# A change to a kernel

A Trainium2 kernel in Tile for eight cores. Each change is traced through the code before it is run; then its result is given, and at the end why.

## The inputs

From the reference program:

~~~python
kernel_name = 'mk_recurrent_d1_jaxref_r8_4da4af'
~~~

The reference program's inputs, by name, type and shape, before any split over the cores:

~~~text
L0_attn_x: bfloat16 [8, 512, 128]
L0_attn_Wkqv: bfloat16 [4, 128, 384]
L0_attn_Wm1: bfloat16 [4, 128, 256]
L0_attn_bm1: bfloat16 [4, 256]
L0_attn_Wm2: bfloat16 [4, 128, 128]
L0_attn_bm2: bfloat16 [4, 128]
L0_attn_gn_g: bfloat16 [4, 128]
L0_attn_gn_b: bfloat16 [4, 128]
L0_attn_Wf1: bfloat16 [4, 128, 256]
L0_attn_bf1: bfloat16 [4, 256]
L0_attn_Wf2: bfloat16 [4, 256, 128]
L0_attn_bf2: bfloat16 [4, 128]
L0_attn_ln_g: bfloat16 [4, 128]
L0_attn_ln_b: bfloat16 [4, 128]
L0_ffn_gate_w: bfloat16 [128, 8]
L0_ffn_w1: bfloat16 [8, 128, 512]
L0_ffn_b1: bfloat16 [8, 512]
L0_ffn_w2: bfloat16 [8, 512, 128]
L0_ffn_b2: bfloat16 [8, 128]
~~~

## The kernel

This version passes the check below.

~~~python
import numpy as np
import ml_dtypes
import concourse.bass as bass
import concourse.tile as tile
from concourse import mybir
from contextlib import ExitStack
BF = mybir.dt.bfloat16
FH = mybir.dt.float16
F32 = mybir.dt.float32
AF = mybir.ActivationFunctionType
OP = mybir.AluOpType
AX = mybir.AxisListType
L, S, D, NT, E = 4, 512, 128, 4, 8
ZS = 1.0 / 256.0
PS = 1.0 / 256.0
def input_shard_spec():
    return {"L0_attn_x": (("core_a", "core_b", "hbm"), None, None)}
def kernel(tc: tile.TileContext, ins: dict, outs: list) -> None:
    nc = tc.nc
    out = outs[0]
    V, A, P, T = nc.vector, nc.scalar, nc.gpsimd, nc.tensor
    eye = np.eye(128, dtype=np.float32)
    one = np.ones((128, 128), np.float32)
    tok = np.arange(512, dtype=np.float32).reshape(4, 128).T
    rn_np = (1.0 + np.sqrt(tok)) * np.sqrt(128.0) * ZS
    desc_np = np.tile(np.arange(8, 0, -1, dtype=np.float32)[None, :], (128, 4))
    cf_np = np.concatenate([rn_np, np.full((128, 4), -0.5), np.full((128, 4), 1e-5), desc_np], 1).astype(np.float32)
    blob = np.concatenate(
        [
            eye.astype(ml_dtypes.bfloat16).view(np.uint16),
            eye.astype(np.float16).view(np.uint16),
            (np.triu(one) * ZS).astype(np.float16).view(np.uint16),
            np.ascontiguousarray(cf_np).view(np.uint16),
        ],
        1,
    )
    c_d = nc.inline_tensor(np.ascontiguousarray(blob).view(np.float32), name="c_d")
    EPSM = float(1e-5 * PS * PS)
    with ExitStack() as es:
        cp = es.enter_context(tc.sbuf_pool(name="const", bufs=1))
        wk = es.enter_context(tc.sbuf_pool(name="work", bufs=2))
        sm = es.enter_context(tc.sbuf_pool(name="small", bufs=4))
        dr = es.enter_context(tc.tile_pool(name="dr", bufs=1, space=bass.MemoryType.DRAM))
        ps = es.enter_context(tc.psum_pool(name="ps", bufs=5))
        pm = es.enter_context(tc.psum_pool(name="pm", bufs=3))
        def pst(shape, dt=F32, name="c"):
            return ps.tile(shape, dt, tag="c", name=name)
        def pmt(shape, dt=F32, name="m"):
            return pm.tile(shape, dt, tag="m", name=name)
        X = cp.tile([128, 4, 128], BF, name="X")
        x_d = ins["L0_attn_x"][0]
        nc.sync.dma_start(out=X[:], in_=x_d.rearrange("(t p) d -> p t d", p=128))
        cst = cp.tile([128, blob.shape[1] // 2], F32, name="cst")
        nc.sync.dma_start(out=cst[:], in_=c_d[:])
        wkqv = [cp.tile([128, n, 384], BF, name=f"wkqv{n}") for n in (1, L - 1)]
        wm1 = [cp.tile([128, n, 256], BF, name=f"wm1{n}") for n in (1, L - 1)]
        wkqv_d = ins["L0_attn_Wkqv"].rearrange("l d f -> d l f")
        wm1_d = ins["L0_attn_Wm1"].rearrange("l d f -> d l f")
        nc.sync.dma_start(out=wkqv[0][:], in_=wkqv_d[:, 0:1, :])
        nc.sync.dma_start(out=wm1[0][:], in_=wm1_d[:, 0:1, :])
        R = cp.tile([128, 128], BF, name="R")
        rows, NR = {}, 32
        names = ["L0_attn_gn_g", "L0_attn_gn_b", "L0_attn_bf2", "L0_attn_ln_g", "L0_attn_ln_b", "L0_attn_bm2"]
        def param_rows(nms, eng):
            for nm in nms:
                r = 8 + 4 * names.index(nm)
                eng.dma_start(out=R[r : r + 4, :], in_=ins[nm][:, :])
                rows[nm] = r
        param_rows(names[3:], nc.sync)
        gw = cp.tile([128, 8], BF, name="gw")
        nc.sync.dma_start(out=gw[:], in_=ins["L0_ffn_gate_w"][:, :])
        XP = cp.tile([128, 4, 128], BF, name="XP")
        nc.sync.dma_start(out=XP[:], in_=x_d.rearrange("(p k) d -> p k d", k=4))
        bm2r = cp.tile([1, L, 128], BF, name="bm2r")
        nc.sync.dma_start(out=bm2r[:], in_=ins["L0_attn_bm2"][:, :].unsqueeze(0))
        bf1r = cp.tile([1, L, 256], BF, name="bf1r")
        nc.sync.dma_start(out=bf1r[:], in_=ins["L0_attn_bf1"][:, :].unsqueeze(0))
        wm2 = cp.tile([128, L, 128], BF, name="wm2")
        nc.sync.dma_start(out=wm2[:], in_=ins["L0_attn_Wm2"].rearrange("l d f -> d l f"))
        wf1 = cp.tile([128, L, 256], BF, name="wf1")
        nc.sync.dma_start(out=wf1[:], in_=ins["L0_attn_Wf1"].rearrange("l d f -> d l f"))
        wf2 = cp.tile([128, L, 2, 128], BF, name="wf2")
        nc.sync.dma_start(out=wf2[:], in_=ins["L0_attn_Wf2"].rearrange("l (h p) d -> p l h d", p=128))
        lgB = cp.tile([128, L, 128], BF, name="lgB")
        nc.sync.dma_start(out=lgB[:], in_=ins["L0_attn_ln_g"][:, :].partition_broadcast(128))
        lbB = cp.tile([128, L, 128], BF, name="lbB")
        nc.sync.dma_start(out=lbB[:], in_=ins["L0_attn_ln_b"][:, :].partition_broadcast(128))
        nc.sync.dma_start(out=wkqv[1][:], in_=wkqv_d[:, 1:L, :])
        nc.sync.dma_start(out=wm1[1][:], in_=wm1_d[:, 1:L, :])
        w1 = cp.tile([128, E, 128, 4], BF, name="w1")
        nc.sync.dma_start(out=w1[:].rearrange("p e f c -> p e (f c)"), in_=ins["L0_ffn_w1"].rearrange("e d f -> d e f"))
        w2 = cp.tile([128, E, 4, 128], BF, name="w2")
        nc.sync.dma_start(out=w2[:].rearrange("p e c d -> p e (c d)"), in_=ins["L0_ffn_w2"].rearrange("e (p c) d -> p e (c d)", p=128))
        b1r = cp.tile([8, 128, 4], BF, name="b1r")
        b2r = cp.tile([8, 128], BF, name="b2r")
        nc.sync.dma_start(out=b1r[:].rearrange("e f c -> e (f c)"), in_=ins["L0_ffn_b1"][:, :])
        nc.sync.dma_start(out=b2r[:], in_=ins["L0_ffn_b2"][:, :])
        identb = cst[:, 0:64].bitcast(BF)
        ident, upper = cst[:, 64:128].bitcast(FH), cst[:, 128:192].bitcast(FH)
        cf = cst[:, 192:236]
        rn, nhalf, epst = cf[:, 0:4], cf[:, 4:8], cf[:, 8:12]
        desc = cf[:, 12:44].rearrange("p (t e) -> p t e", e=8)
        onesb = cp.tile([128, 128], BF, name="onesb")
        invN = cp.tile([128, 128], BF, name="invN")
        inv128 = cp.tile([128, 128], BF, name="inv128")
        cent = cp.tile([128, 128], FH, name="cent")
        ones1_t = cp.tile([1, 256], FH, name="ones1")
        epsc_t = cp.tile([1, 1], FH, name="epsc")
        ones1, epsc = ones1_t[:], epsc_t[:]
        first = len(nc.cur_bb.bb.instructions)
        es.enter_context(nc.allow_low_precision(reason="rounded for the ones matmul either way"))
        V.memset(epsc, float(np.sqrt(128 * 1e-5)))
        warm = cp.tile([1, 1], FH, name="warm")
        A.activation(out=warm[:], in_=epsc, func=AF.Gelu)
        V.memset(ones1, 1.0)
        V.memset(onesb[:], 1.0)
        V.memset(invN[:], 1.0 / 65536.0)
        V.memset(inv128[:], 1.0 / 128.0)
        P.dma_start(out=R[0:8, :], in_=ins["L0_attn_bm1"].rearrange("l (h d) -> (l h) d", d=128))
        param_rows(names[:3], P)
        def rsqrt(dst, src, n):
            P.tensor_tensor(out=dst, in0=src, in1=nhalf[:, 0:n], op=OP.pow)
        jobs, clock, banks = [], [0], [0]
        class Job:
            def __init__(self, stages, deps=(), rel=None):
                self.stages, self.deps, self.rel = stages, list(deps), rel
                self.at, self.last, self.eng = 0, -1, None
                jobs.append(self)
            def step(self, budget):
                eng, cost, fn = self.stages[self.at]
                if budget is not None:
                    if budget.get(eng, 0) < 0.5 * cost:
                        return False
                    if self.at and self.eng != eng and self.last == clock[0]:
                        return False
                    if not self.at:
                        if any(d.at < len(d.stages) or d.last == clock[0] for d in self.deps):
                            return False
                        if self.rel is not None and banks[0] >= 3:
                            return False
                    budget[eng] -= cost
                if not self.at and self.rel is not None:
                    banks[0] += 1
                fn()
                if self.at == self.rel:
                    banks[0] -= 1
                self.last, self.eng = clock[0], eng
                self.at += 1
                return True
        def fill(**budget):
            clock[0] += 1
            for jb in list(jobs):
                while jb.at < len(jb.stages) and jb.step(budget):
                    pass
                if jb.at == len(jb.stages):
                    jobs.remove(jb)
        def flush():
            while jobs:
                jb = jobs.pop(0)
                while jb.at < len(jb.stages):
                    jb.step(None)
        PT = cp.tile([128, 32], F32, name="PT")
        bmA = cp.tile([128, L], F32, name="bmA")
        bmG = cp.tile([128, L], F32, name="bmG")
        def params():
            pt_ps = pmt([128, 64], BF, "pt_ps")
            T.transpose(pt_ps[:, 0:NR], R[0:NR, :], identb[0:NR, 0:NR])
            V.tensor_copy(out=PT[:, 0:NR], in_=pt_ps[:, 0:NR])
            V.tensor_scalar(out=bmG[:], in0=PT[:, 1:8:2], scalar1=0.5, scalar2=None, op0=OP.mult)
            V.tensor_scalar(out=bmA[:], in0=PT[:, 0:8:2], scalar1=PS, scalar2=None, op0=OP.mult)
        def par(nm, i):
            return PT[:, rows[nm] + i : rows[nm] + i + 1]
        AT, W1f, W2h, Wbar, Wf2c, bfr, gbb, b2c = ([None] * L for _ in range(8))
        tmp = {}
        def prep_a(l):
            def t(i):
                def f():
                    if i == 0:
                        tmp["tpw", l] = pmt([128, 3, 128], BF, "tpw")
                    T.transpose(tmp["tpw", l][:, i, :], wkqv[l > 0][:, max(l - 1, 0), i * 128 : (i + 1) * 128], identb)
                return f
            def ev():
                tmp["wT", l] = wk.tile([128, 3, 128], BF, name="wT")
                A.activation(out=tmp["wT", l][:], in_=tmp["tpw", l][:], func=AF.Copy)
            def f1():
                tmp["fold", l] = pmt([128, 384], F32, "fold")
                wT = tmp["wT", l]
                T.matmul(tmp["fold", l][:, 0:128], lhsT=wT[:, 1, :], rhs=wT[:, 0, :], start=True, stop=True)
            def f2():
                T.matmul(tmp["fold", l][:, 128:384], lhsT=tmp["wT", l][:, 2, :], rhs=wm1[l > 0][:, max(l - 1, 0), :], start=True, stop=True)
            def ev2():
                fw = cp.tile([128, 384], FH, name=f"fw{l}")
                A.activation(out=fw[:], in_=tmp["fold", l][:], func=AF.Copy)
                AT[l], W1f[l] = fw[:, 0:128], fw[:, 128:384]
            return [("T", 0.1, t(0)), ("T", 0.1, t(1)), ("T", 0.1, t(2)), ("A", 0.37, ev), ("T", 0.1, f1), ("T", 0.2, f2), ("A", 0.37, ev2)]
        def prep_b1(l):
            def h2_():
                h2 = W2h[l] = cp.tile([128, 128], BF, name=f"w2h{l}")
                ws = tmp["ws", l] = cp.tile([128, 1], F32, name=f"ws{l}")
                A.activation(out=h2[:], in_=wm2[:, l, :], func=AF.Copy, scale=0.5, accum_out=ws[:])
            def wb_():
                wb = Wbar[l] = cp.tile([128, 128], BF, name=f"wb{l}")
                A.activation(out=wb[:], in_=invN[:], func=AF.Copy, scale=tmp["ws", l][:])
            return [("A", 0.25, h2_), ("A", 0.25, wb_)]
        def prep_c(l):
            def cc_():
                cc = b2c[l] = cp.tile([128, 2], BF, name=f"b2c{l}")
                V.tensor_copy(out=cc[:, 0:1], in_=par("L0_attn_bf2", l))
                V.tensor_scalar(out=cc[:, 1:2], in0=par("L0_attn_bm2", l), scalar1=PS, scalar2=None, op0=OP.mult)
                g = gbb[l] = cp.tile([128, 1], F32, name=f"gbb{l}")
                V.tensor_tensor(out=g[:], in0=par("L0_attn_gn_b", l), in1=par("L0_attn_bf2", l), op=OP.add)
            def bp_():
                tmp["bp", l] = pmt([1, 256], F32, "bp")
                T.matmul(tmp["bp", l][:], lhsT=b2c[l][:, 0:1], rhs=wf1[:, l, :], start=True, stop=True)
            def br_():
                br = bfr[l] = cp.tile([1, 256], FH, name=f"bfr{l}")
                V.tensor_tensor(out=br[:], in0=bf1r[:, l, :], in1=tmp["bp", l][:], op=OP.subtract)
            return [("V", 0.2, cc_), ("T", 0.25, bp_), ("V", 0.34, br_)]
        def prep_b2(l):
            def rs_(h):
                def f():
                    if h == 0:
                        tmp["rs", l] = cp.tile([128, 2], F32, name=f"rs{l}")
                    junk = wk.tile([128, 128], BF, name="junk")
                    A.activation(out=junk[:], in_=wf2[:, l, h, :], func=AF.Copy, scale=-1.0 / 128, accum_out=tmp["rs", l][:, h : h + 1])
                return f
            def wc_(h):
                def f():
                    if h == 0:
                        Wf2c[l] = cp.tile([128, 2, 128], FH, name=f"wf2c{l}")
                    A.activation(out=Wf2c[l][:, h, :], in_=wf2[:, l, h, :], func=AF.Identity, bias=tmp["rs", l][:, h : h + 1])
                return f
            return [("A", 0.25, rs_(0)), ("A", 0.25, rs_(1)), ("A", 0.25, wc_(0)), ("A", 0.25, wc_(1))]
        def now(stages):
            for _, _, f in stages:
                f()
        b2s = cp.tile([1, L, 128], BF, name="b2s")
        def stats(x, name, ts):
            m = cp.tile([128, len(ts), 2], F32, name=f"mv{name}")
            sts = [sm.tile([128, 6], F32, name="st0") for _ in ts]
            for k, t in enumerate(ts):
                V.bn_stats(out=sts[k][:], in_=x[:, t, :])
            for k, t in enumerate(ts):
                V.bn_aggr(out=m[:, k, :], in_=sts[k][:])
            v = sm.tile([128, 4], F32, name="ve0")[:, 0 : len(ts)]
            V.tensor_tensor(out=v, in0=m[:, :, 1], in1=epst[:, 0 : len(ts)], op=OP.add)
            r = cp.tile([128, len(ts)], F32, name=f"rstd{name}")
            rsqrt(r[:], v, len(ts))
            return m, r
        def new_h(eng):
            h = wk.tile([128, 4, 132], FH, name="htok")
            eng.memset(h[:, :, 128:129], 1.0)
            return h
        now(prep_a(0))
        htok = new_h(V)
        xnT = cp.tile([128, 512], FH, name="xnT")
        mr = [stats(X, f"a{hf}", (2 * hf, 2 * hf + 1)) for hf in range(2)]
        V.tensor_scalar(out=cent[:], in0=ident, scalar1=-1.0 / 128.0, scalar2=None, op0=OP.add)
        for hf in range(2):
            mv0, rstd0 = mr[hf]
            tp = pst([128, 2, 128], FH, "tp")
            for k in range(2):
                t = 2 * hf + k
                V.tensor_scalar(out=htok[:, t, 0:128], in0=X[:, t, :], scalar1=mv0[:, k, 0:1], scalar2=rstd0[:, k : k + 1], op0=OP.subtract, op1=OP.mult)
                T.transpose(tp[:, k, :], htok[:, t, 0:128], ident)
            A.activation(out=xnT[:, hf * 256 : hf * 256 + 256], in_=tp[:].rearrange("p t d -> p (t d)"), func=AF.Copy)
        mvp, rstdp = stats(XP, "p", (0, 1, 2, 3))
        xT = cp.tile([128, 512], BF, name="xT")
        xnP = cp.tile([128, 512], FH, name="xnP")
        lg = cp.tile([128, 4, 8], F32, name="lg")
        dd = cp.tile([128, 4, 8], F32, name="dd")
        m8 = cp.tile([128, 4, 8], F32, name="m8")
        sel = cp.tile([128, 4, 8], F32, name="sel")
        selb = cp.tile([128, 8, 4], BF, name="selb")
        sT32 = cp.tile([32, 128], BF, name="sT32")
        sd = dr.tile([8, 512], BF, name="sd")
        selB = cp.tile([128, 8, 512], BF, name="selB")
        sel8 = cp.tile([8, 512], BF, name="sel8")
        te = cp.tile([128, 4, 8], F32, name="te")
        dn = cp.tile([128, 4, 8], F32, name="dn")
        cw = cp.tile([128, 4], F32, name="cw")
        hcw = cp.tile([128, 4], F32, name="hcw")
        xm = cp.tile([128, 8, 512], FH, name="xm")
        hm = cp.tile([128, 4, 512], FH, name="hm")
        yacc = cp.tile([128, 4, 128], F32, name="yacc")
        ff = cp.tile([128, 4, 128], F32, name="ff")
        gg = cp.tile([128, 4, 128], F32, name="gg")
        G1 = cp.tile([128, 4, 128], F32, name="G1")
        X1 = cp.tile([128, 4, 128], F32, name="X1")
        B4 = [128, 4, 8]
        def route_t():
            xp = tmp["xp"] = pmt([128, 4, 128], BF, "xp")
            for t in range(4):
                T.transpose(xp[:, t, :], XP[:, t, :], identb)
        def route_x():
            A.activation(out=xT[:], in_=tmp["xp"][:].rearrange("p t d -> p (t d)"), func=AF.Copy)
        def route_l():
            lp = tmp["lp"] = pmt([128, 5, 8], F32, "lp")
            for t in range(4):
                T.matmul(lp[:, t, :], lhsT=xT[:, t * 128 : (t + 1) * 128], rhs=gw[:], start=True, stop=True)
            T.matmul(lp[:, 4, :], lhsT=onesb[:], rhs=gw[:], start=True, stop=True)
        def route_g():
            lp = tmp["lp"]
            gsum = sm.tile([128, 8], F32, name="gsum")
            V.tensor_copy(out=gsum[:], in_=lp[:, 4, :])
            nm = sm.tile([128, 4], F32, name="nm")
            V.tensor_scalar(out=nm[:], in0=mvp[:, :, 0], scalar1=-1.0, scalar2=None, op0=OP.mult)
            for t in range(4):
                V.scalar_tensor_tensor(out=lg[:, t, :], in0=gsum[:], scalar=nm[:, t : t + 1], in1=lp[:, t, :], op0=OP.mult, op1=OP.add)
        def route_m():
            lm = sm.tile([128, 4], F32, name="lm")
            V.tensor_reduce(out=lm[:], in_=lg[:], axis=AX.X, op=OP.max)
            V.tensor_tensor(out=dd[:], in0=lg[:], in1=lm[:].unsqueeze(2).to_broadcast(B4), op=OP.subtract)
            V.scalar_tensor_tensor(out=m8[:], in0=dd[:], scalar=0.0, in1=desc, op0=OP.is_ge, op1=OP.mult)
            fm = sm.tile([128, 4], F32, name="fm")
            V.tensor_reduce(out=fm[:], in_=m8[:], axis=AX.X, op=OP.max)
            V.tensor_tensor(out=selb[:].rearrange("p e t -> p t e"), in0=m8[:], in1=fm[:].unsqueeze(2).to_broadcast(B4), op=OP.is_equal)
            V.tensor_tensor(out=sel[:], in0=m8[:], in1=fm[:].unsqueeze(2).to_broadcast(B4), op=OP.is_equal)
        def route_s():
            tmp["sp_"] = pmt([32, 128], BF, "sp_")
            T.transpose(tmp["sp_"][:], selb[:].rearrange("p e t -> p (e t)"), identb)
        def route_d():
            V.tensor_copy(out=sT32[:], in_=tmp["sp_"][:])
            nc.sync.dma_start(out=sd[:, :].rearrange("e (t p) -> (e t) p", p=128), in_=sT32[:])
            nc.sync.dma_start(out=selB[:], in_=sd[:, :].partition_broadcast(128))
            nc.sync.dma_start(out=sel8[:], in_=sd[:, :])
            V.tensor_tensor(out=dd[:], in0=dd[:], in1=rstdp[:].unsqueeze(2).to_broadcast(B4), op=OP.mult)
        def route_e():
            A.activation(out=te[:], in_=dd[:], func=AF.Tanh, scale=0.5)
        def route_w():
            V.tensor_scalar(out=dn[:], in0=te[:], scalar1=-1.0, scalar2=1.0, op0=OP.mult, op1=OP.add)
            V.reciprocal(out=dn[:], in_=dn[:])
            V.scalar_tensor_tensor(out=dn[:], in0=te[:], scalar=1.0, in1=dn[:], op0=OP.add, op1=OP.mult)
            V.tensor_reduce(out=cw[:], in_=dn[:], axis=AX.X, op=OP.add)
            V.reciprocal(out=cw[:], in_=cw[:])
            V.tensor_scalar(out=hcw[:], in0=cw[:], scalar1=0.5, scalar2=None, op0=OP.mult)
        def route_p():
            A.activation(out=xnP[:].rearrange("d (k p) -> d k p", k=4), in_=xnT[:].rearrange("d (p k) -> d k p", k=4), func=AF.Copy)
        def moe_xm(e):
            eng, key, cost = (V, "V", 0.34) if e < 4 else (P, "P", 1.1)
            return [(key, cost, lambda: eng.tensor_tensor(out=xm[:, e, :], in0=xnP[:], in1=selB[:, e, :], op=OP.mult))]
        def moe_w1(c, hf):
            sl = slice(hf * 256, hf * 256 + 256)
            k = ("hp", c, hf)
            def mm(e):
                def f():
                    if e < 0:
                        tmp[k] = pmt([128, 256], F32, "hp")
                        T.matmul(tmp[k][:], lhsT=b1r[:, :, c], rhs=sel8[:, sl], start=True, stop=False)
                    else:
                        T.matmul(tmp[k][:], lhsT=w1[:, e, :, c], rhs=xm[:, e, sl], start=False, stop=(e == E - 1))
                return f
            ev = lambda: A.activation(out=hm[:, c, sl], in_=tmp[k][:], func=AF.Gelu)
            return [("T", 0.12, mm(e)) for e in range(-1, E)] + [("A", 0.27, ev)]
        def moe_w2(e, hf):
            ts = slice(2 * hf, 2 * hf + 2)
            key = ("yp", e, hf)
            def mm(k, c):
                def f():
                    t = 2 * hf + k
                    if (k, c) == (0, 0):
                        tmp[key] = pmt([128, 2, 128], F32, "yp")
                    T.matmul(tmp[key][:, k, :], lhsT=hm[:, c, t * 128 : (t + 1) * 128], rhs=w2[:, e, c, :], start=(c == 0), stop=(c == 3))
                return f
            def ev():
                if e == 0:
                    V.tensor_copy(out=yacc[:, ts, :], in_=tmp[key][:])
                else:
                    V.copy_predicated(yacc[:, ts, :], sel[:, ts, e].unsqueeze(2).to_broadcast([128, 2, 128]).bitcast(mybir.dt.uint32), tmp[key][:])
            return [("T", 0.06, mm(k, c)) for k in range(2) for c in range(4)] + [("V", 0.34, ev)]
        def moe_end(t):
            key = ("e", t)
            def b():
                tmp[key] = pmt([128, 128], F32, "bp2")
                T.matmul(tmp[key][:], lhsT=sel8[:, t * 128 : (t + 1) * 128], rhs=b2r[:], start=True, stop=True)
            def f():
                V.tensor_tensor(out=ff[:, t, :], in0=yacc[:, t, :], in1=tmp[key][:], op=OP.add)
            def th():
                tmp["tg", t] = cp.tile([128, 128], F32, name=f"tg{t}")
                A.activation(out=tmp["tg", t][:], in_=ff[:, t, :], func=AF.Tanh, scale=hcw[:, t : t + 1])
            def g1():
                V.tensor_scalar(out=ff[:, t, :], in0=ff[:, t, :], scalar1=hcw[:, t : t + 1], scalar2=None, op0=OP.mult)
            def g2():
                V.scalar_tensor_tensor(out=gg[:, t, :], in0=tmp["tg", t][:], scalar=1.0, in1=ff[:, t, :], op0=OP.add, op1=OP.mult)
            def p1():
                P.tensor_tensor(out=G1[:, t, :], in0=gg[:, t, :], in1=lgB[:, L - 1, :], op=OP.mult)
            def p2():
                P.tensor_tensor(out=X1[:, t, :], in0=gg[:, t, :], in1=lbB[:, L - 1, :], op=OP.mult)
            def p3():
                P.tensor_tensor(out=X1[:, t, :], in0=X1[:, t, :], in1=XP[:, t, :], op=OP.add)
            return [("T", 0.1, b), ("V", 0.2, f), ("A", 0.3, th), ("V", 0.2, g1), ("V", 0.2, g2), ("P", 0.38, p1), ("P", 0.38, p2), ("P", 0.38, p3)]
        def queue_jobs():
            Job([("V", 0.8, route_w)])
            def prep(l):
                preps[l] = [Job(prep_a(l), rel=6), Job(prep_b1(l)), Job(prep_c(l), rel=2), Job(prep_b2(l))]
            prep(1)
        def queue_moe():
            jx = [Job(moe_xm(e)) for e in range(E)]
            preps[2] = [Job(prep_a(2), rel=6), Job(prep_b1(2)), Job(prep_c(2), rel=2), Job(prep_b2(2))]
            j1 = [[Job(moe_w1(c, hf), deps=jx, rel=9) for c in range(4)] for hf in range(2)]
            preps[3] = [Job(prep_a(3), rel=6), Job(prep_b1(3)), Job(prep_c(3), rel=2), Job(prep_b2(3))]
            for hf in range(2):
                j2 = [Job(moe_w2(e, hf), deps=j1[hf], rel=8) for e in range(E)]
                for t in (2 * hf, 2 * hf + 1):
                    Job(moe_end(t), deps=j2, rel=1)
        fin, preps = {}, {}
        def evac(eng, dst, src):
            if eng is A:
                A.activation(out=dst, in_=src, func=AF.Copy)
            else:
                V.tensor_copy(out=dst, in_=src)
        def layer(l, hT, htok):
            last = l == L - 1
            for jb in preps.get(l, ()):
                while jb.at < len(jb.stages):
                    jb.step(None)
            HS = [slice(0, 256), slice(256, 512)]
            TS = [slice(t * 128, t * 128 + 128) for t in range(4)]
            qT = wk.tile([128, 512], FH, name="qT")
            for hf in range(2):
                qp = pst([128, 256], F32, "qp")
                T.matmul(qp[:], lhsT=AT[l], rhs=hT[:, HS[hf]], start=True, stop=True)
                evac(A if hf == 0 else V, qT[:, HS[hf]], qp[:])
            Hp = pst([128, 3, 129], F32, "Hp")
            Hs = wk.tile([128, 3, 132], FH, name="Hs")
            sT = wk.tile([128, 4, 128], FH, name="sT")
            zs = wk.tile([128, 4, 128], FH, name="zs")
            rT = wk.tile([128, 512], FH, name="rT")
            hb = wk.tile([128, 512], FH, name="hb")
            def gram(c, t):
                T.matmul(Hp[:, c, :], lhsT=htok[:, t, 0:128], rhs=htok[:, t, 0:129], start=(t == 0), stop=(t == c))
            def score(hf):
                sp = pst([128, 2, 128], F32, "sp")
                for k in range(2):
                    t = 2 * hf + k
                    T.matmul(sp[:, k, :], lhsT=hT[:, TS[t]], rhs=qT[:, TS[t]], start=True, stop=True)
                V.tensor_tensor(out=sT[:, 2 * hf : 2 * hf + 2, :], in0=sp[:], in1=upper.unsqueeze(1).to_broadcast([128, 2, 128]), op=OP.mult)
            for c, t in ((0, 0), (1, 0), (1, 1), (2, 0), (2, 1)):
                gram(c, t)
            score(0)
            gram(2, 2)
            A.activation(out=Hs[:, :, 0:129], in_=Hp[:], func=AF.Copy, scale=ZS)
            score(1)
            if l == 0:
                route_t()
                params()
                pc0 = prep_c(0)
                now(pc0[:1])
                V.tensor_scalar(out=b2s[:], in0=bm2r[:], scalar1=PS, scalar2=None, op0=OP.mult)
                route_x()
            else:
                fill(T=0.4, A=0.5)
            for hf in range(2):
                P.tensor_scalar(out=hb[:, HS[hf]], in0=hT[:, HS[hf]], scalar1=gbb[l][:], scalar2=None, op0=OP.add)
            tq = pst([128, 4], F32, "tq")
            def zmm(o, t, c0, c1):
                if t:
                    T.matmul(o, lhsT=qT[:, TS[t]], rhs=Hs[:, t - 1, c0:c1], start=True, stop=False)
                T.matmul(o, lhsT=sT[:, t, :], rhs=htok[:, t, c0:c1], start=(t == 0), stop=True)
            def zmain(hf):
                zp = pst([128, 2, 128], F32, "zp")
                for k in range(2):
                    zmm(zp[:, k, :], 2 * hf + k, 0, 128)
                evac(A, zs[:, 2 * hf : 2 * hf + 2, :], zp[:])
            zmm(tq[:, 0:1], 0, 128, 129)
            zmm(tq[:, 1:2], 1, 128, 129)
            zmain(0)
            zmm(tq[:, 2:3], 2, 128, 129)
            zmm(tq[:, 3:4], 3, 128, 129)
            zmain(1)
            if l:
                fill(T=0.6, A=0.3)
            c1_ = sm.tile([128, 4], F32, name="c1")
            V.tensor_tensor(out=c1_[:], in0=tq[:], in1=rn, op=OP.max)
            cc = sm.tile([128, 4], F32, name="cc")
            V.scalar_tensor_tensor(out=cc[:], in0=tq[:], scalar=-1.0, in1=c1_[:], op0=OP.mult, op1=OP.max)
            rc = sm.tile([128, 4], F32, name="rc")
            V.reciprocal(out=rc[:], in_=cc[:])
            for hf in range(2):
                rp = pst([128, 2, 128], F32, "rp")
                for k in range(2):
                    t = 2 * hf + k
                    dg = wk.tile([128, 128], FH, name="dg", bufs=4)
                    V.tensor_scalar(out=dg[:], in0=ident, scalar1=rc[:, t : t + 1], scalar2=None, op0=OP.mult)
                    T.matmul(rp[:, k, :], lhsT=zs[:, t, :], rhs=dg[:], start=True, stop=True)
                evac(A if hf == 0 else V, rT[:, HS[hf]], rp[:].rearrange("p k i -> p (k i)"))
            if l == 0:
                now(prep_b1(0))
                route_l()
                route_g()
            else:
                fill(T=0.6, V=0.34, P=4.0)
            pp = wk.tile([128, 512], FH, name="pp")
            pab = sm.tile([128, 2], BF, name="pab")
            eab = sm.tile([128, 2], BF, name="eab")
            gps, aps, mps = [], [], []
            for hf in range(2):
                for lst, h in ((gps, 1), (aps, 0)):
                    o = pst([128, 256], F32, "ga")
                    T.matmul(o[:], lhsT=W1f[l][:, h * 128 : h * 128 + 128], rhs=rT[:, HS[hf]], start=True, stop=True)
                    lst.append(o)
                th = wk.tile([128, 256], FH, name="th")
                A.activation(out=th[:], in_=gps[hf][:], func=AF.Tanh, bias=bmG[:, l : l + 1], scale=0.5)
                ab = wk.tile([128, 256], FH, name="ab")
                A.activation(out=ab[:], in_=aps[hf][:], func=AF.Identity, bias=bmA[:, l : l + 1], scale=PS)
                w = wk.tile([128, 256], FH, name="w")
                V.scalar_tensor_tensor(out=w[:], in0=gps[hf][:], scalar=PT[:, 2 * l + 1 : 2 * l + 2], in1=ab[:], op0=OP.add, op1=OP.mult)
                V.scalar_tensor_tensor(out=pp[:, HS[hf]], in0=th[:], scalar=1.0, in1=w[:], op0=OP.add, op1=OP.mult, accum_out=pab[:, hf : hf + 1])
            if l:
                fill(T=1.0, A=0.5)
            mm = None
            for hf in range(2):
                mp = pst([128, 256], F32, "mp")
                T.matmul(mp[:], lhsT=b2s[:, l, :], rhs=ones1, start=True, stop=False)
                mps.append(mp)
            mm = pst([128, 2], F32, "mm")
            T.matmul(mm[:, 0:1], lhsT=inv128[:], rhs=b2c[l][:, 1:2], start=True, stop=False)
            for hf in range(2):
                mp = mps[hf]
                T.matmul(mp[:], lhsT=W2h[l][:], rhs=pp[:, HS[hf]], start=False, stop=True)
                sq = wk.tile([128, 256], BF, name="sq")
                A.activation(out=sq[:], in_=mp[:], func=AF.Square, accum_out=eab[:, hf : hf + 1])
            for hf in range(2):
                T.matmul(mm[:, 0:1], lhsT=Wbar[l][:], rhs=pab[:, hf : hf + 1], start=False, stop=(hf == 1))
            if l == 0:
                route_m()
            else:
                fill(V=0.34, T=0.4)
            ms = sm.tile([128, 2], F32, name="ms")
            V.tensor_copy(out=ms[:, 0:1], in_=mm[:, 0:1])
            V.tensor_scalar(out=ms[:, 1:2], in0=ms[:, 0:1], scalar1=ms[:, 0:1], scalar2=EPSM, op0=OP.mult, op1=OP.subtract)
            mg = sm.tile([128, 1], F32, name="mg")
            V.tensor_scalar(out=mg[:], in0=ms[:, 0:1], scalar1=par("L0_attn_gn_g", l), scalar2=-1.0, op0=OP.mult, op1=OP.mult)
            if l == 0:
                route_s()
            for hf in range(2):
                T.matmul(mm[:, 1:2], lhsT=invN[:], rhs=eab[:, hf : hf + 1], start=(hf == 0), stop=(hf == 1))
            vv = sm.tile([128, 1], F32, name="vv")
            V.tensor_scalar(out=vv[:], in0=mm[:, 1:2], scalar1=ms[:, 1:2], scalar2=None, op0=OP.subtract)
            rr = sm.tile([128, 1], F32, name="rr")
            rsqrt(rr[:], vv[:], 1)
            us = []
            for hf in range(2):
                u = wk.tile([128, 256], F32, name="u")
                A.activation(out=u[:], in_=mps[hf][:], func=AF.Identity, bias=mg[:], scale=par("L0_attn_gn_g", l))
                us.append(u)
            if l == 0:
                now(pc0[1:])
                route_d()
            fps = []
            def fbias(h):
                fp = pst([128, 256], F32, "fp")
                T.matmul(fp[:], lhsT=bfr[l][:, h * 128 : (h + 1) * 128], rhs=ones1, start=True, stop=False)
                fps.append(fp)
            fbias(0)
            fbias(1)
            if l == 0:
                now(prep_b2(0))
                queue_jobs()
                fill(T=1.3)
            else:
                fill(T=1.0, V=0.34, A=0.4)
            y = wk.tile([128, 512], FH, name="y")
            gl = [wk.tile([128, 512], FH, name=f"gl{h}") for h in range(2)]
            for hf in range(2):
                V.scalar_tensor_tensor(out=y[:, HS[hf]], in0=us[hf][:], scalar=rr[:], in1=hb[:, HS[hf]], op0=OP.mult, op1=OP.add)
                if hf:
                    fbias(0)
                    fbias(1)
                for h in range(2):
                    fp = fps[2 * hf + h]
                    T.matmul(fp[:], lhsT=wf1[:, l, h * 128 : (h + 1) * 128], rhs=y[:, HS[hf]], start=False, stop=True)
                    A.activation(out=gl[h][:, HS[hf]], in_=fp[:], func=AF.Gelu)
            dps = []
            for hf in range(2):
                dp = pst([128, 2, 129], F32, "dp")
                for k in range(2):
                    T.matmul(dp[:, k, 128:129], lhsT=ones1[:, 0:128], rhs=epsc, start=True, stop=True)
                dps.append(dp)
            if l == 0:
                route_e()
                route_p()
            fill(T=0.5, V=1.4, A=0.37, P=0.6)
            nh = new_h(P) if not last else None
            hTn = wk.tile([128, 512], FH, name="hT") if not last else None
            rss = []
            for hf in range(2):
                dp = dps[hf]
                for k in range(2):
                    t = 2 * hf + k
                    sl = slice(t, 512, 4) if last else TS[t]
                    T.matmul(dp[:, k, 0:128], lhsT=y[:, sl], rhs=cent[:], start=True, stop=False)
                    T.matmul(dp[:, k, 0:128], lhsT=gl[0][:, sl], rhs=Wf2c[l][:, 0, :], start=False, stop=False)
                    T.matmul(dp[:, k, 0:128], lhsT=gl[1][:, sl], rhs=Wf2c[l][:, 1, :], start=False, stop=True)
                ve = sm.tile([128, 2], F32, name="ve")
                for k in range(2):
                    sq = wk.tile([128, 129], BF, name="sq2")
                    A.activation(out=sq[:], in_=dp[:, k, :], func=AF.Square, scale=float(1.0 / np.sqrt(128.0)), accum_out=ve[:, k : k + 1])
                rs = sm.tile([128, 2], F32, name="rsd")
                rsqrt(rs[:], ve[:], 2)
                rss.append(rs)
            if last:
                flush()
                for hf in range(2):
                    hs2 = slice(2 * hf, 2 * hf + 2)
                    xo = wk.tile([128, 2, 128], F32, name="xo")
                    for k in range(2):
                        V.scalar_tensor_tensor(out=xo[:, k, :], in0=dps[hf][:, k, 0:128], scalar=rss[hf][:, k : k + 1], in1=G1[:, 2 * hf + k, :], op0=OP.mult, op1=OP.mult)
                    V.tensor_tensor(out=fin["mine"][hf][:], in0=xo[:], in1=X1[:, hs2, :], op=OP.add)
                return None, None
            fill(T=1.0, V=0.68, A=0.4)
            lgp, lbp = par("L0_attn_ln_g", l), par("L0_attn_ln_b", l)
            for hf in range(2):
                hs2 = slice(2 * hf, 2 * hf + 2)
                xg = wk.tile([128, 2, 128], FH, name="xg")
                V.tensor_tensor(out=xg[:], in0=dps[hf][:, :, 0:128], in1=rss[hf][:].unsqueeze(2).to_broadcast([128, 2, 128]), op=OP.mult)
                tp = pst([128, 2, 128], FH, "tp")
                for k in range(2):
                    T.transpose(tp[:, k, :], xg[:, k, :], ident)
                tf = tp[:].rearrange("p t d -> p (t d)")
                xq = wk.tile([128, 2, 128], FH, name="xq")
                V.tensor_tensor(out=xq[:], in0=xg[:], in1=lgB[:, l, :].unsqueeze(1).to_broadcast([128, 2, 128]), op=OP.mult)
                if hf == 0:
                    A.activation(out=hTn[:, HS[hf]], in_=tf, func=AF.Identity, bias=lbp, scale=lgp)
                else:
                    V.tensor_scalar(out=hTn[:, HS[hf]], in0=tf, scalar1=lgp, scalar2=lbp, op0=OP.mult, op1=OP.add)
                P.tensor_tensor(out=nh[:, hs2, 0:128], in0=xq[:], in1=lbB[:, l, :].unsqueeze(1).to_broadcast([128, 2, 128]), op=OP.add)
            if l == 0:
                queue_moe()
                fill(V=1.4, P=2.2)
            else:
                fill(T=0.5)
            return hTn, nh
        fin["mine"] = [cp.tile([128, 2, 128], BF, name=f"mine{i}") for i in range(2)]
        hT = xnT
        for l in range(L):
            hT, htok = layer(l, hT, htok)
        prev = {}
        for i in list(nc.cur_bb.bb.instructions)[first:]:
            if i.engine not in [e.engine for e in (V, A, P, T)]:
                continue
            if i.engine in prev:
                tc.add_manual_dep(i, prev[i.engine], mybir.DependencyInfo(mybir.DependencyClass.NoSync, mybir.DependencyReason.DATA), reason="order")
            prev[i.engine] = i.name
        mine = fin["mine"]
        every = [cp.tile([128, 8, 256], BF, name=f"every{i}") for i in range(2)]
        with tc.collective(replica_groups=[list(range(8))], shared_outs=[every[0][:], every[1][:]], sems=2) as cc:
            for i in range(2):
                cc.remote_dma_broadcast_einops(every[i][:], mine[i][:].rearrange("p t d -> p (t d)"), remote_sem=cc.sems[i], repeat="R p f -> S p R f")
            for i in range(2):
                cc.wait_inc(cc.sems[i], 16, acquire=[every[i][:]])
        for i in range(2):
            nc.sync.dma_start(
                out=out[:, :, :].rearrange("r (p k) d -> p r k d", k=4)[:, :, 2 * i : 2 * i + 2, :],
                in_=every[i][:].rearrange("p r (k d) -> p r k d", d=128),
            )
~~~

## The check

Each version is built for the chip and then run in the instruction-level simulator with its race detector on. The run must end, and the outputs must be finite and agree with the reference within bounds. A version can fail by a data race, a semaphore race, a deadlock, NaN or inf, wrong values, a read of memory that it has not written, or a refusal by the build. The simulator fills memory that was never written with NaN and refuses most reads of bytes that still belong to an earlier tile. Tile gives a tile its slot at its first write; tiles of one tag take their slots in the order in which the code first writes them, while other ready work may be reordered; a deadlock over slots is found when the kernel is built. The race detector takes semaphore waits and drains, with what follows from them, as order. Queue order serves between TensorE's matmuls and transposes, except in the row-tile case below; on another engine it does not order a compute instruction's write after an earlier compute instruction's read, whatever the distance. It also counts as data races, when nothing orders them, two engines on one PSUM bank and 32-partition quadrant, reads included; two matmuls from different row tiles of one tiling mode into one bank and quadrant; and two Pool instructions in which different Q7 cores both read or both write the same 16 partitions, the cores being counted from each operand's start partition. A wait on an engine's compute instruction covers its earlier compute instructions. Most reads of SBUF or PSUM bytes last written under another tensor's name are refused, padding included.

## Change 1, to the kernel above

~~~diff
--- before.py
+++ after.py
@@ -41,12 +41,14 @@
         wk = es.enter_context(tc.sbuf_pool(name="work", bufs=2))
         sm = es.enter_context(tc.sbuf_pool(name="small", bufs=4))
         dr = es.enter_context(tc.tile_pool(name="dr", bufs=1, space=bass.MemoryType.DRAM))
-        ps = es.enter_context(tc.psum_pool(name="ps", bufs=5))
+        ps = es.enter_context(tc.psum_pool(name="ps", bufs=4))
+        pz = es.enter_context(tc.psum_pool(name="pz", bufs=1))
         pm = es.enter_context(tc.psum_pool(name="pm", bufs=3))
         def pst(shape, dt=F32, name="c"):
             return ps.tile(shape, dt, tag="c", name=name)
         def pmt(shape, dt=F32, name="m"):
             return pm.tile(shape, dt, tag="m", name=name)
+        misc = pz.tile([128, 512], F32, name="misc")
         X = cp.tile([128, 4, 128], BF, name="X")
         x_d = ins["L0_attn_x"][0]
         nc.sync.dma_start(out=X[:], in_=x_d.rearrange("(t p) d -> p t d", p=128))
@@ -109,6 +111,8 @@
         ones1, epsc = ones1_t[:], epsc_t[:]
         first = len(nc.cur_bb.bb.instructions)
         es.enter_context(nc.allow_low_precision(reason="rounded for the ones matmul either way"))
+        wide = cp.tile([128, 256], BF, name="wide")
+        V.memset(wide[:], 0.0)
         V.memset(epsc, float(np.sqrt(128 * 1e-5)))
         warm = cp.tile([1, 1], FH, name="warm")
         A.activation(out=warm[:], in_=epsc, func=AF.Gelu)
@@ -147,18 +151,27 @@
                 self.last, self.eng = clock[0], eng
                 self.at += 1
                 return True
-        def fill(**budget):
+        def fill(keep=True, **budget):
             clock[0] += 1
             for jb in list(jobs):
                 while jb.at < len(jb.stages) and jb.step(budget):
                     pass
                 if jb.at == len(jb.stages):
                     jobs.remove(jb)
+            if keep:
+                pulse(int(budget.get("T", 0) / 0.107))
+        def force(jb):
+            while jb.at < len(jb.stages):
+                while not jb.at and jb.rel is not None and banks[0] >= 3:
+                    o = next(o for o in jobs if o.rel is not None and 0 < o.at <= o.rel)
+                    o.step(None)
+                jb.step(None)
         def flush():
             while jobs:
-                jb = jobs.pop(0)
-                while jb.at < len(jb.stages):
-                    jb.step(None)
+                fill(T=9, V=9, A=9, P=9, keep=False)
+        def pulse(n):
+            for _ in range(n):
+                T.matmul(misc[:, 256:512], lhsT=wide[:, 0:128], rhs=wide[:], start=True, stop=True)
         PT = cp.tile([128, 32], F32, name="PT")
         bmA = cp.tile([128, L], F32, name="bmA")
         bmG = cp.tile([128, L], F32, name="bmG")
@@ -251,6 +264,7 @@
             h = wk.tile([128, 4, 132], FH, name="htok")
             eng.memset(h[:, :, 128:129], 1.0)
             return h
+        pulse(12)
         now(prep_a(0))
         htok = new_h(V)
         xnT = cp.tile([128, 512], FH, name="xnT")
@@ -412,8 +426,7 @@
         def layer(l, hT, htok):
             last = l == L - 1
             for jb in preps.get(l, ()):
-                while jb.at < len(jb.stages):
-                    jb.step(None)
+                force(jb)
             HS = [slice(0, 256), slice(256, 512)]
             TS = [slice(t * 128, t * 128 + 128) for t in range(4)]
             qT = wk.tile([128, 512], FH, name="qT")
@@ -449,10 +462,10 @@
                 V.tensor_scalar(out=b2s[:], in0=bm2r[:], scalar1=PS, scalar2=None, op0=OP.mult)
                 route_x()
             else:
-                fill(T=0.4, A=0.5)
+                fill(T=0.4, A=0.3)
             for hf in range(2):
                 P.tensor_scalar(out=hb[:, HS[hf]], in0=hT[:, HS[hf]], scalar1=gbb[l][:], scalar2=None, op0=OP.add)
-            tq = pst([128, 4], F32, "tq")
+            tq = misc[:, 8 * l : 8 * l + 4]
             def zmm(o, t, c0, c1):
                 if t:
                     T.matmul(o, lhsT=qT[:, TS[t]], rhs=Hs[:, t - 1, c0:c1], start=True, stop=False)
@@ -468,12 +481,11 @@
             zmm(tq[:, 2:3], 2, 128, 129)
             zmm(tq[:, 3:4], 3, 128, 129)
             zmain(1)
-            if l:
-                fill(T=0.6, A=0.3)
+            fill(T=0.7, A=0.3)
             c1_ = sm.tile([128, 4], F32, name="c1")
-            V.tensor_tensor(out=c1_[:], in0=tq[:], in1=rn, op=OP.max)
+            V.tensor_tensor(out=c1_[:], in0=tq, in1=rn, op=OP.max)
             cc = sm.tile([128, 4], F32, name="cc")
-            V.scalar_tensor_tensor(out=cc[:], in0=tq[:], scalar=-1.0, in1=c1_[:], op0=OP.mult, op1=OP.max)
+            V.scalar_tensor_tensor(out=cc[:], in0=tq, scalar=-1.0, in1=c1_[:], op0=OP.mult, op1=OP.max)
             rc = sm.tile([128, 4], F32, name="rc")
             V.reciprocal(out=rc[:], in_=cc[:])
             for hf in range(2):
@@ -488,8 +500,9 @@
                 now(prep_b1(0))
                 route_l()
                 route_g()
+                fill(T=0.3)
             else:
-                fill(T=0.6, V=0.34, P=4.0)
+                fill(T=0.3, V=0.34, P=4.0)
             pp = wk.tile([128, 512], FH, name="pp")
             pab = sm.tile([128, 2], BF, name="pab")
             eab = sm.tile([128, 2], BF, name="eab")
@@ -506,14 +519,13 @@
                 w = wk.tile([128, 256], FH, name="w")
                 V.scalar_tensor_tensor(out=w[:], in0=gps[hf][:], scalar=PT[:, 2 * l + 1 : 2 * l + 2], in1=ab[:], op0=OP.add, op1=OP.mult)
                 V.scalar_tensor_tensor(out=pp[:, HS[hf]], in0=th[:], scalar=1.0, in1=w[:], op0=OP.add, op1=OP.mult, accum_out=pab[:, hf : hf + 1])
-            if l:
-                fill(T=1.0, A=0.5)
+            fill(T=1.2, A=0.5)
             mm = None
             for hf in range(2):
                 mp = pst([128, 256], F32, "mp")
                 T.matmul(mp[:], lhsT=b2s[:, l, :], rhs=ones1, start=True, stop=False)
                 mps.append(mp)
-            mm = pst([128, 2], F32, "mm")
+            mm = misc[:, 8 * l + 4 : 8 * l + 6]
             T.matmul(mm[:, 0:1], lhsT=inv128[:], rhs=b2c[l][:, 1:2], start=True, stop=False)
             for hf in range(2):
                 mp = mps[hf]
@@ -559,7 +571,7 @@
                 queue_jobs()
                 fill(T=1.3)
             else:
-                fill(T=1.0, V=0.34, A=0.4)
+                fill(T=1.3, V=0.34, A=0.4)
             y = wk.tile([128, 512], FH, name="y")
             gl = [wk.tile([128, 512], FH, name=f"gl{h}") for h in range(2)]
             for hf in range(2):
@@ -580,7 +592,7 @@
             if l == 0:
                 route_e()
                 route_p()
-            fill(T=0.5, V=1.4, A=0.37, P=0.6)
+            fill(T=0.6, V=1.4, A=0.37, P=0.6)
             nh = new_h(P) if not last else None
             hTn = wk.tile([128, 512], FH, name="hT") if not last else None
             rss = []
@@ -608,7 +620,7 @@
                         V.scalar_tensor_tensor(out=xo[:, k, :], in0=dps[hf][:, k, 0:128], scalar=rss[hf][:, k : k + 1], in1=G1[:, 2 * hf + k, :], op0=OP.mult, op1=OP.mult)
                     V.tensor_tensor(out=fin["mine"][hf][:], in0=xo[:], in1=X1[:, hs2, :], op=OP.add)
                 return None, None
-            fill(T=1.0, V=0.68, A=0.4)
+            fill(T=1.2, V=0.68, A=0.4)
             lgp, lbp = par("L0_attn_ln_g", l), par("L0_attn_ln_b", l)
             for hf in range(2):
                 hs2 = slice(2 * hf, 2 * hf + 2)
~~~

### Trace

1. Hunks in order.
 - PSUM pools: `ps` 5 to 4 buffers, new `pz` with 1, `pm` stays at 3; `misc` is [128, 512] F32.
 - New SBUF tile `wide` [128, 256] BF, zeroed by VectorE.
 - `fill` gains `keep` and ends in `pulse`; new `force`; `flush` rewritten on `fill`; `pulse` writes `misc[:, 256:512]`.
 - `pulse(12)` before `prep_a(0)`.
 - The preps loop at the head of `layer` calls `force`.
 - `tq` becomes `misc[:, 8l:8l+4]`, `mm` becomes `misc[:, 8l+4:8l+6]`; both leave tag "c".
 - Several `fill` budgets change, and three calls now also run at l = 0.

2. Space and operands. Banks are 4 + 1 + 3 = 8, and `misc` is 512 × 4 = 2048 bytes, exactly one bank. `wide` adds 512 bytes per partition; the large tiles (`w1`, `w2`, `xm`, `selB`, `every` at 8 KiB each, the latter in total) leave the sum far under 208 KiB. The pulse has K = 128, M = 128, N = 256, bf16 operands in SBUF and fp32 output in one bank, which is legal. `V.memset(wide[:], 0.0)` is written before `pulse(12)`, under the same name, so no NaN is read.

3. Slots of tag "c" with four buffers. T first-writes every one of these tiles, and the closing loop chains each engine in code order, so a first write must never need a slot whose last access comes later in the code.
 - Start: two `tp`, each read within its own trip.
 - `qp0`, `qp1` are evacuated at once. `Hp` stays open across `sp0`; then `Hs` reads it before `sp1`. At most two are live.
 - `zp`, `rp`: one at a time. `gps`/`aps`: two per trip, all read inside that trip.
 - `mp0`, `mp1` stay live to the two `u` activations, which come before `fbias(0)`.
 - `fp0`, `fp1` end at their Gelu in trip 0, then `fp2`, `fp3` are opened.
 - The last layer opens nothing after `dp1`.
 The maximum is two, and even strict rotation works: `fp2` would reuse `mp0`, the next `qp0` would reuse `dp0`. Removing `tq` and `mm` pays for the lost buffer.

4. Does a pulse destroy an open accumulation in the `misc` bank? The Trainium skill's PSUM page says a first matmul clears the written bits of the whole 2 KiB bank in its quadrants, not the data, and that a later non-first matmul then overwrites. So each `misc` group must have no other start in it.
 - `zmm(tq[:, 1:2], 1, 128, 129)` issues `start=True, stop=False` and then `start=False` back to back; columns 2 and 3 do likewise, column 0 has one matmul. `zmain` writes `zp`, another bank, and the next pulses come from `fill(T=0.7, A=0.3)` after `zmain(1)`.
 - `mm[:, 0:1]` opens with `inv128` after `fill(T=1.2, A=0.5)`. Up to `stop=(hf == 1)` on the `Wbar` matmuls only two `mp` matmuls intervene, in other banks. `fill(V=0.34, T=0.4)` comes after.
 - `mm[:, 1:2]` is two adjacent matmuls. Its start clears the bit of column 0, whose sum is complete.
 TensorE is held to code order by `add_manual_dep`, so no pulse slides in. Sums survive.

5. Columns: l = 0 uses 0–5, l = 1 8–13, l = 3 24–29; pulses use 256–511. No overlap, and nobody reads pulse output or an unwritten column.

6. Bank collision: pulses write the bank in which VectorE reads `tq` and `mm`. For example, `fill(T=0.7, A=0.3)` issues up to 6 pulses just before `c1_` reads `tq`, and `fill(T=0.3)` follows two later reads. All accesses are to one tensor, `misc`, and the framework serializes any same-bank pair of two engines within a tensor, whatever the columns. Every pulse therefore precedes or follows a read through a semaphore. No cycle results, since each edge points back in code order. Row tiles: every `misc` matmul contracts over 128 partitions, so there is a single row tile and TensorE queue order serves.

7. `fill` arithmetic. `budget` is reduced in place, so `pulse` gets what remains. A stage can run at half its cost and leave T slightly negative; `range` of a nonpositive number is empty. Calls without T use 0. At l = 0 the three newly unconditional fills find `jobs` empty, as `queue_jobs()` comes later, after `fbias`; they only pulse.

8. `force`. A job counts in `banks` from its stage 0 until stage `rel` has run, which is exactly `0 < o.at <= o.rel`. With banks at 3, three started jobs exist in `jobs`, since removal needs completion, so `next` finds one. Each `o.step(None)` advances it until a bank frees. `step(None)` skips the dependency test, but that applies only before stage 0, and `o` has passed it. At most three "m" tiles are then open, matching `pm`. `prep_a` opens `tpw` and then `fold`, but `ev` reads `tpw` first, so one bank at a time.

9. `flush`. Can the loop spin forever? Budgets of 9 cover any stage, and `clock` advances each call, so `last == clock` lapses. The first unfinished job either proceeds or is blocked by three started jobs, which proceed. It terminates with `jobs` empty, hence `G1` and `X1` are emitted before `xo` reads them. `keep=False` matches the named parameter.

10. Could interleaving let a `copy_predicated` precede the `e == 0` copy into `yacc`? Jobs are scanned in list order, costs are equal and budgets only fall, so if e = 0 is refused V, so is e = 1. For starts, a bank freed mid-scan by a job later than e = 0 would need a later started holder; within a half these are the e ≥ 1 jobs or `moe_end`, which depends on all of them. By induction e = 0 starts first, and `force` picks the first started job in the list. The order holds.

11. `wT` has two buffers; only `prep_a(2)` and `prep_a(3)` can overlap, as `prep_a(1)` is forced at layer 1. No third is opened. `every`, `cc.sems` and the output DMAs are unchanged.

12. Weighing: no fault was found. The riskiest new access is the pulse into the bank holding `tq` and `mm`; it closes by the adjacency of each group's matmuls and by `misc` being one tensor tracked per bank. Four "c" slots suffice. The forecast is that the version passes.

Verdict before the run: it passes the check (chance of passing: 88 in 100).

### Result

The version passed the check.

## Why change 1 passed

A near version deadlocked:

~~~text
concourse.bass_interp.DeadlockException: Deadlock detected!
Tile bp_911 (needed by I-912, InstMatmult from kernel.py::221) is waiting for a slot of tag 'm' of pool 'pm' (bufs=3); all of that tag's slots are held by hp_759, hp_873, tpw_662.
If the tiles on a line above must be live at the same time, raise bufs= for their tag or give some of them another tag.
Core 0, ins I-914, InstTensorTensor from kernel.py::224 deadlocked waiting for instruction I-912, InstMatmult from kernel.py::221 to complete in instruction I-914
Core 0, ins I-917, InstMatmult from kernel.py::430 deadlocked waiting for instruction I-912, InstMatmult from kernel.py::221 to start in instruction I-917
[cut]
~~~

From that version to this one:

~~~diff
--- before.py
+++ after.py
@@ -161,4 +161,10 @@
             if keep:
                 pulse(int(budget.get("T", 0) / 0.107))
+        def force(jb):
+            while jb.at < len(jb.stages):
+                while not jb.at and jb.rel is not None and banks[0] >= 3:
+                    o = next(o for o in jobs if o.rel is not None and 0 < o.at <= o.rel)
+                    o.step(None)
+                jb.step(None)
         def flush():
             while jobs:
@@ -421,6 +427,5 @@
             last = l == L - 1
             for jb in preps.get(l, ()):
-                while jb.at < len(jb.stages):
-                    jb.step(None)
+                force(jb)
             HS = [slice(0, 256), slice(256, 512)]
             TS = [slice(t * 128, t * 128 + 128) for t in range(4)]
~~~

The place most likely to break is tag "m", which has three slots in `pm`, when `layer` forces preparation jobs out of turn. A job such as `prep_c` (`rel=2`) first writes its tile `bp` in `bp_`. If three started jobs already hold tiles that only their later stages release, and those stages stand further on in code order, `bp` can never get a slot, because `add_manual_dep` chains each engine in code order.

`force` closes this: while the job is unstarted and `banks[0] >= 3`, it runs `o.step(None)` on a started holder with `0 < o.at <= o.rel`. That emits the holder's remaining stages up to the release before `jb.step(None)` begins.

The near version had the plain loop `jb.step(None)` there. With a budget of None, `step` skips the test `banks[0] >= 3`, so the job started regardless. Its message shows the outcome: `bp_911` waits for a slot of tag 'm' in `pm` (bufs=3), held by `hp_759`, `hp_873` and `tpw_662`. These are two `moe_w1` tiles and one `prep_a` tile, all of jobs whose `ev` was not yet emitted.

On a chip. No chip run of this version is shown, and a pass in the simulator leaves that open.

The trace in hindsight. The forecast was right. Step 8 decided it: the bank count is never below the number of "m" tiles that the started jobs hold open, and a holder always exists for `next`. Step 3 rightly found four slots enough for tag "c".
Step 1, "three calls now also run at l = 0": correct, at `fill(T=0.7, A=0.3)`, `fill(T=0.3)` and `fill(T=1.2, A=0.5)`.
Step 7 holds for l = 0: jobs are queued later.
Step 11, "only `prep_a(2)` and `prep_a(3)` can overlap", stands. `queue_moe` queues them at the end of layer 0, while `prep_a(1)` may still be open, but the `fill(V=1.4, P=2.2)` after it gives no T budget, and `prep_a` begins with a T stage. Neither can start before layer 1 has forced `preps[1]`, so no third `wT` is open.

To carry over. When a scheduler forces jobs out of turn over a tag with few slots and engines are chained in code order, check that the forced path obeys the same slot count as the ordinary one, by advancing a started holder to its release first.
